# Graph-attention phase: compare split between engines, single-sided softmax scaling, matmul unit order in the first and last half-pairs, reordered start-up

A Trainium2 kernel in raw Bass, reviewed for correctness before it was run.

## The reference

~~~python
import numpy as np
import jax
import jax.numpy as jnp
def _softmax(x, axis=-1):
    return jax.nn.softmax(x, axis=axis)
def _gelu(x):
    return jax.nn.gelu(x, approximate=True)
def _silu(x):
    return jax.nn.silu(x)
def _sigmoid(x):
    return jax.nn.sigmoid(x)
def _layernorm(x, axis=-1, eps=1e-05):
    m = jnp.mean(x, axis=axis, keepdims=True)
    v = jnp.var(x, axis=axis, keepdims=True)
    return (x - m) / jnp.sqrt(v + eps)
def _scatter_add(tgt, idx, src, axis=0):
    return tgt.at[idx].add(src)
def _segment_sum(src, seg, n):
    return jax.ops.segment_sum(src, seg, n)
kernel_name = 'mk_adj_ffn_d1_adj_r2_b1c21b'
def setup_inputs(seed: int=0):
    np.random.seed(seed)
    _w = jnp.asarray
    def _rec_inputs():
        import jax
        import jax.numpy as jnp
        _gk = jax.random.key(seed)
        x = -0.0002928 + 1 * jax.random.normal(jax.random.fold_in(_gk, 1), (2048, 512), jnp.float32)
        _a = jax.random.bernoulli(jax.random.fold_in(_gk, 2), 0.0078125, (2048, 2048))
        _a = jnp.logical_or(_a, jnp.swapaxes(_a, -1, -2))
        _a = jnp.logical_or(_a, jnp.eye(2048, dtype=bool))
        _af = _a.astype(jnp.float32)
        adj = _af
        return (x, adj)
    x, adj = _rec_inputs()
    def _L0_gnn_setup():
        import jax, jax.numpy as jnp
        import numpy as np
        N = 2048
        D_IN = 512
        H = 16
        DH = D_IN // H
        ALPHA = 0.2
        MASK_VAL = -65500.0
        key = jax.random.key(seed)
        ks = jax.random.split(key, 7)
        x = jax.random.normal(ks[0], (N, D_IN), dtype=jnp.float32)
        adj = jax.random.randint(ks[1], (N, N), 0, 2).astype(jnp.float32)
        s = 1.0 / np.sqrt(D_IN)
        W_seq = jax.random.normal(ks[2], (D_IN, D_IN), dtype=jnp.float32) * s
        a1 = jax.random.normal(ks[3], (DH,), dtype=jnp.float32) / np.sqrt(DH)
        a2 = jax.random.normal(ks[4], (DH,), dtype=jnp.float32) / np.sqrt(DH)
        W_out = jax.random.normal(ks[5], (D_IN, D_IN), dtype=jnp.float32) * s
        b_out = jax.random.normal(ks[6], (D_IN,), dtype=jnp.float32) * 0.01
        return {'x': x, 'adj': adj, 'W_seq': W_seq, 'a1': a1, 'a2': a2, 'W_out': W_out, 'b_out': b_out}
    _L0_gnn_all = _L0_gnn_setup()
    _L0_gnn_in = {k: v for k, v in _L0_gnn_all.items() if k in ('W_seq', 'a1', 'a2', 'W_out', 'b_out')}
    del _L0_gnn_all
    def _L0_ffn_setup():
        import jax, jax.numpy as jnp
        import numpy as np
        MICRO_BATCHES = 2
        TOP_K = 2
        LN_EPS = 1e-05
        B, S, D = (4, 2048, 512)
        E = 8
        DFF = 4 * D
        def _layernorm(x, g, b):
            mu = jnp.mean(x, axis=-1, keepdims=True)
            var = jnp.mean(jnp.square(x - mu), axis=-1, keepdims=True)
            return (x - mu) * jax.lax.rsqrt(var + LN_EPS) * g + b
        key = jax.random.key(seed)
        ks = jax.random.split(key, 12)
        sd = 1.0 / np.sqrt(D)
        sf = 1.0 / np.sqrt(DFF)
        return {'x': jax.random.normal(ks[0], (B, S, D), dtype=jnp.float32), 'ln_g': jnp.ones((D,), jnp.float32), 'ln_b': jnp.zeros((D,), jnp.float32), 'attn_w': jax.random.normal(ks[1], (D, D), jnp.float32) * sd, 'attn_b': jnp.zeros((D,), jnp.float32), 'gate_w': jax.random.normal(ks[2], (D, E), jnp.float32) * sd, 'w1': jax.random.normal(ks[3], (E, D, DFF), jnp.float32) * sd, 'b1': jnp.zeros((E, DFF), jnp.float32), 'w2': jax.random.normal(ks[4], (E, DFF, D), jnp.float32) * sf, 'b2': jnp.zeros((E, D), jnp.float32), 'next_w': jax.random.normal(ks[5], (D, D), jnp.float32) * sd, 'next_b': jnp.zeros((D,), jnp.float32)}
    _L0_ffn_all = _L0_ffn_setup()
    _L0_ffn_in = {k: v for k, v in _L0_ffn_all.items() if k in ('ln_g', 'ln_b', 'attn_w', 'attn_b', 'gate_w', 'w1', 'b1', 'w2', 'b2', 'next_w', 'next_b')}
    del _L0_ffn_all
    return {'x': x, 'adj': adj, 'L0_gnn_W_seq': _L0_gnn_in['W_seq'], 'L0_gnn_a1': _L0_gnn_in['a1'], 'L0_gnn_a2': _L0_gnn_in['a2'], 'L0_gnn_W_out': _L0_gnn_in['W_out'], 'L0_gnn_b_out': _L0_gnn_in['b_out'], 'L0_ffn_ln_g': _L0_ffn_in['ln_g'], 'L0_ffn_ln_b': _L0_ffn_in['ln_b'], 'L0_ffn_attn_w': _L0_ffn_in['attn_w'], 'L0_ffn_attn_b': _L0_ffn_in['attn_b'], 'L0_ffn_gate_w': _L0_ffn_in['gate_w'], 'L0_ffn_w1': _L0_ffn_in['w1'], 'L0_ffn_b1': _L0_ffn_in['b1'], 'L0_ffn_w2': _L0_ffn_in['w2'], 'L0_ffn_b2': _L0_ffn_in['b2'], 'L0_ffn_next_w': _L0_ffn_in['next_w'], 'L0_ffn_next_b': _L0_ffn_in['next_b']}
def reference(x, adj, L0_gnn_W_seq, L0_gnn_a1, L0_gnn_a2, L0_gnn_W_out, L0_gnn_b_out, L0_ffn_ln_g, L0_ffn_ln_b, L0_ffn_attn_w, L0_ffn_attn_b, L0_ffn_gate_w, L0_ffn_w1, L0_ffn_b1, L0_ffn_w2, L0_ffn_b2, L0_ffn_next_w, L0_ffn_next_b):
    import jax
    import jax.numpy as jnp
    def _L0_gnn_ref(x, adj, W_seq, a1, a2, W_out, b_out):
        import jax, jax.numpy as jnp
        import numpy as np
        N = 2048
        D_IN = 512
        H = 16
        DH = D_IN // H
        ALPHA = 0.2
        MASK_VAL = -65500.0
        seq = (x @ W_seq).reshape(N, H, DH)
        score1 = jnp.einsum('nhd,d->hn', seq, a1)
        score2 = jnp.einsum('nhd,d->hn', seq, a2)
        scores = score1[:, :, None] + score2[:, None, :]
        scores = jax.nn.leaky_relu(scores, negative_slope=ALPHA)
        scores = scores + (1.0 - adj)[None, :, :] * MASK_VAL
        attn = jax.nn.softmax(scores, axis=-1)
        hidden = jnp.einsum('hij,jhd->ihd', attn, seq).reshape(N, D_IN)
        hidden = hidden @ W_out + b_out
        return jax.nn.elu(hidden)
    def _L0_ffn_ref(x, ln_g, ln_b, attn_w, attn_b, gate_w, w1, b1, w2, b2, next_w, next_b):
        import jax, jax.numpy as jnp
        import numpy as np
        MICRO_BATCHES = 2
        TOP_K = 2
        LN_EPS = 1e-05
        B, S, D = (4, 2048, 512)
        E = 8
        DFF = 4 * D
        def _layernorm(x, g, b):
            mu = jnp.mean(x, axis=-1, keepdims=True)
            var = jnp.mean(jnp.square(x - mu), axis=-1, keepdims=True)
            return (x - mu) * jax.lax.rsqrt(var + LN_EPS) * g + b
        Bx, Sx, Dx = x.shape
        N = Bx * Sx
        x_flat = x.reshape(N, Dx)
        x_attn = _layernorm(x_flat, ln_g, ln_b) @ attn_w + attn_b + x_flat
        logits = x_attn @ gate_w
        _ = jax.lax.top_k(logits, TOP_K)
        tpe = N // (MICRO_BATCHES * E)
        g = x_attn.reshape(MICRO_BATCHES, E, tpe, Dx)
        h = jax.nn.gelu(jnp.einsum('metd,edf->metf', g, w1) + b1[None, :, None, :], approximate=False)
        y = jnp.einsum('metf,efd->metd', h, w2) + b2[None, :, None, :]
        out = jax.nn.gelu(y @ next_w + next_b, approximate=False)
        return out.reshape(Bx, Sx, Dx)
    x = x + _L0_gnn_ref(_layernorm(x, axis=-1), adj, L0_gnn_W_seq, L0_gnn_a1, L0_gnn_a2, L0_gnn_W_out, L0_gnn_b_out)
    x = x + _L0_ffn_ref(_layernorm(x, axis=-1)[None], L0_ffn_ln_g, L0_ffn_ln_b, L0_ffn_attn_w, L0_ffn_attn_b, L0_ffn_gate_w, L0_ffn_w1, L0_ffn_b1, L0_ffn_w2, L0_ffn_b2, L0_ffn_next_w, L0_ffn_next_b)[0]
    return x
_drawn_inputs = setup_inputs
def setup_inputs(seed=0):
    import zlib
    import numpy as np
    out = dict(_drawn_inputs(seed))
    spreads = {'L0_ffn_ln_g': (1.0, 0.2),
     'L0_ffn_ln_b': (0.0, 0.1),
     'L0_ffn_attn_b': (0.0, 0.1),
     'L0_ffn_b1': (0.0, 0.1),
     'L0_ffn_b2': (0.0, 0.1),
     'L0_ffn_next_b': (0.0, 0.1)}
    factors = {'L0_gnn_b_out': 6.052}
    for name, (base, spread) in spreads.items():
        noise = np.random.default_rng([zlib.crc32(name.encode()), seed]).standard_normal(out[name].shape)
        drawn = base * np.exp(spread * noise) if base else spread * noise
        out[name] = jnp.asarray(drawn.astype(out[name].dtype))
    for name, factor in factors.items():
        out[name] = (out[name] * factor).astype(out[name].dtype)
    return out
~~~

## The kernel before

This version passed the check below.

Parts that the change does not touch are left out, as marked.

~~~python
from contextlib import ExitStack
import concourse.bass as bass
from concourse import mybir
F32 = mybir.dt.float32
F16 = mybir.dt.float16
BF16 = mybir.dt.bfloat16
F8 = mybir.dt.float8e4
U8 = mybir.dt.uint8
U32 = mybir.dt.uint32
ALU = mybir.AluOpType
ACT = mybir.ActivationFunctionType
AX = mybir.AxisListType
P = 128
N = 2048
D = 512
H = 16
DH = D // H
V1 = DH + 1
T = N // P
K = D // P
E = 8
F = 2048
FT = F // P
HALF = N // 2
PAIRS = H // 2
VEC = E * K + 2 * K
EPS = 1e-5
WS = 2.0 ** 10
XS = 2.0 ** 8
HS = 2.0 ** 6
KAPPA = 2.0 ** 10
BIG = 2.0 ** 100
NEG1 = 184.0
POS1 = 56.0
DVE_CMP = {(0, 1), (1, 1), (2, 1)}
def gat_moe_kernel(nc, x, adj, w_seq, a1, a2, w_out, b_out, ln_g, ln_b, attn_w, attn_b, w1, b1,
                   w2, b2, next_w, next_b, out):
    ctx = ExitStack()
    with ctx:
        def sb(name, shape, dt):
            return ctx.enter_context(nc.sbuf_tensor(name, shape, dt))
        def sem(name):
            return ctx.enter_context(nc.semaphore(name))
        def view(region, start, dt, *dims):
# ... lines 45 to 71 left out
        mask_u32 = view(region_m, 0, U32, T, N // 4)
        wseq_f = view(region_x, 0, F32, K, D)
        wother_f = view(region_x, 8192, F32, K * D)
        xn0 = [view(region_x, 16384 + 2048 * u, F32, D) for u in range(2)]
        xnT_hi = [view(region_x, 20480 + 2048 * u, F16, K, P) for u in range(2)]
        xnT_lo = [view(region_x, 21504 + 2048 * u, F16, K, P) for u in range(2)]
        s1T = view(region_x, 24832, F32, N)
        wa_f = view(region_x, 33280, F32, K, 2, H)
        wa_hi = view(region_x, 33792, F16, K, 2 * H)
        wa_lo = view(region_x, 34048, F16, K, 2 * H)
        a_row = view(region_x, 34304, F32, 2, DH)
        s12 = view(region_e, 0, F32, T, 2 * H)
        su = view(region_e, 2048, F32, T, H)
        st_a = view(region_e, 3072, F32, T, H)
        st_c = view(region_e, 4096, F32, T, H)
        g_u8 = [view(region_g, 32768 * b, U8, T, 2, HALF) for b in range(2)]
        g_f8 = [view(region_g, 32768 * b, F8, T, 2, HALF) for b in range(2)]
        g_u32 = [view(region_g, 32768 * b, U32, T, 2, HALF // 4) for b in range(2)]
        seqv = view(region_s, 0, F32, T, H * V1)
        s1_row = [view(region_x, 8192 * b, F32, 2, HALF) for b in range(2)]
        w_att = [view(region_x, 16384 + 8448 * b, F16, T, 2, 4 * V1) for b in range(2)]
        w_prod = view(region_x, 33280, F32, T // 2, 2, 2 * V1)
        acc_lo = [view(region_e, 2112 * g, F32, 4, 2, 2 * V1) for g in range(2)]
        acc_s = [view(region_e, 4224 + 2112 * g, F32, 4, 2, 2 * V1) for g in range(2)]
        thr = view(region_c, 0, F32, PAIRS, 2, T, 2)
        e_b = view(region_c, 2048, F32, T, H)
        e_d = view(region_c, 3072, F32, T, H)
        a_c = view(region_c, 4096, F32, T, H, 2)
        thr_now = [sb(f"thr_now{b}", [P, 2, T, 2], F32) for b in range(2)]
        wpart_hi = [view(region_g, 8192 * c, F16, 4, D) for c in range(8)]
        wpart_lo = [view(region_g, 8192 * c + 4096, F16, 4, D) for c in range(8)]
        h_hi = view(region_m, 0, F16, FT, 256)
        h_lo = view(region_m, 8192, F16, FT, 256)
        parts = [(view(region_m, 16384 + 4096 * i, F16, K, 256),
                  view(region_m, 18432 + 4096 * i, F16, K, 256)) for i in range(4)]
        (hidT_hi, hidT_lo), (xlT_hi, xlT_lo), (xaT_hi, xaT_lo), (yT_hi, yT_lo) = parts
        w_stage = [view(region_x, 8192 * s, F32, 4, D) for s in range(2)]
# ... lines 109 to 138 left out
        s1T_dram = nc.dram_tensor("s1T_dram", (H, N), F32, kind="Internal").ap()
        ps = ctx.enter_context(nc.psum_tensor("ps", [P, 8, 512], F32))
# ... lines 141 to 182 left out
        og_ready, out_ready, out_stored = sem("og_ready"), sem("out_ready"), sem("out_stored")
        def settle(eng):
            eng.nop(nofuse=True)
        def wait(eng, semaphore, value):
# ... lines 187 to 193 left out
                one(2 * i, 0)
                one(2 * i + 1, 1)
            for t in range(last, stop):
                one(t, t % 2)
        def is_tile(t):
            return not isinstance(t, int) or 0 <= t < T
        block = ctx.enter_context(nc.Block())
        @block.sync
        def _(sp):
            for i in range(4):
                if i == 1:
                    sp.dma_start(wseq_f, w_seq.rearrange("(k p) n -> p k n", p=P)).then_inc(wseq_in, 16)
                    sp.dma_start(a_row[:, 0, :], a1.partition_broadcast(P)).then_inc(a_in, 16)
                    sp.dma_start(a_row[:, 1, :], a2.partition_broadcast(P)).then_inc(a_in, 16)
                sp.dma_start(x_all[:, 4 * i:4 * i + 4, :], x_t[:, 4 * i:4 * i + 4, :]).then_inc(x_in[i], 16)
            for u in range(2):
                sp.dma_start(adj_f[u], adj_t[:, u, :]).then_inc(adj_in[u], 16)
            with sp.Fori(1, T // 2) as i:
                for u in range(2):
                    sp.wait_ge(adj_cast, 2 * i + u - 1)
                    sp.dma_start(adj_f[u], adj_t[:, 2 * i + u, :]).then_inc(adj_in[u], 16)
            def load_s1_row(q, b):
                sp.dma_start(s1_row[b], s1T_dram[bass.ds(2 * q, 2), b * HALF:(b + 1) * HALF]
                             .partition_broadcast(P)).then_inc(s1_row_in[b], 16)
            sp.wait_ge(s1T_out, 16)
            sp.wait_ge(wother_step, 9)
            for b in range(2):
                load_s1_row(0, b)
            with sp.Fori(1, PAIRS) as q:
                for b in range(2):
                    sp.wait_ge(act_cmp, 16 * q + 8 * b - 8)
                    sp.wait_ge(dve_cmp, 16 * q + 8 * b - 8)
                    load_s1_row(q, b)
            sp.wait_ge(act_cmp, 16 * PAIRS)
            sp.wait_ge(dve_cmp, 16 * PAIRS)
            def load_chunk(e, c, first=False):
                if not first:
                    sp.wait_ge(wlo_done, 8 * e + c - 1)
                src = w1_c[:, e, c] if c < 4 else w2_c[:, e, c - 4]
                sp.dma_start(w_stage[c % 2], src).then_inc(w_in[c % 2], 16)
            for c in range(8):
                load_chunk(0, c, first=(c < 2))
                if c == 5:
                    sp.wait_ge(num_done, 4 * PAIRS)
                    for row, src in ((bout_row, b_out), (battn_row, attn_b), (bnext_row, next_b)):
                        sp.dma_start(row, src.partition_broadcast(P)).then_inc(rows_in, 16)
                    sp.dma_start(x_res, x_e[:, :, 0, :]).then_inc(x_res_in, 16)
            with sp.Fori(1, E) as e:
                for c in range(8):
                    load_chunk(e, c)
                    if c == 0:
                        sp.wait_ge(xl_lo_done, e)
                        sp.dma_start(x_res, x_e[:, :, e, :]).then_inc(x_res_in, 16)
        @block.gpsimd
        def _(pool):
# ... lines 249 to 259 left out
            pool.wait_ge(ident_made, 5)
            def inverse_root(cols, n, root):
                pool.tensor_scalar(ln_v[:, cols], mv[:, cols, 1], EPS, 1.0, ALU.add, ALU.mult).then_inc(root, 1)
                pool.wait_ge(root, n + 1)
                settle(pool)
                pool.tensor_tensor(ln_r[:, cols], ln_v[:, cols], minus_half[:, cols], ALU.pow).then_inc(root, 1)
            for i in range(4):
                pool.wait_ge(ln_step, 2 * i + 2)
                inverse_root(slice(4 * i, 4 * i + 4), 2 * i, ln_root)
            for i, w in enumerate((w_out, attn_w, next_w)):
# ... lines 270 to 275 left out
                pool.wait_ge(wother_in, 16 * (i + 1))
                pool.tensor_scalar(wother_f, wother_f, WS, 1.0, ALU.mult, ALU.mult).then_inc(wother_step, 1)
                pool.wait_ge(wother_step, 3 * i + 1)
                pool.tensor_copy(flat_hi, wother_f).then_inc(wother_step, 1)
                pool.wait_ge(wother_step, 3 * i + 2)
                pool.tensor_tensor(flat_lo, wother_f, flat_hi, ALU.subtract).then_inc(wother_step, 1)
            pool.wait_ge(sT_evac, T)
            pool.dma_start(s1T_dram, s1T[0:H, :]).then_inc(s1T_out, 16)
            pool.wait_ge(smax_done, 1)
            pool.partition_all_reduce(smax_all[:, :], smax[:, :], P, bass.bass_isa.ReduceOp.max)\
                .then_inc(smax_all_done, 1)
            def step(e, ffn=True, ahead=True):
                if ahead:
                    for norm in range(2):
# ... lines 290 to 302 left out
        def _(pe):
# ... lines 304 to 309 left out
            pe.transpose(ps[:, 7, 0:P], b1_rows, ident[:, :])
            pe.transpose(ps[:, 7, P:P + VEC], vec_rows[0:VEC], ident[0:VEC, 0:VEC]).then_inc(cols_turned, 1)
            def turn_adjacency(t, u):
                wait(pe, adj_bin, t + 1)
# ... lines 314 to 337 left out
            def turn_s1(t, u):
                wait(pe, s_evac, t + 1)
                pe.transpose(ps[0:H, 4 + u, P:2 * P], s1_now[u][:, :], ident[:, :]).then_inc(sT_done, 1)
            def setup(t, u):
                if is_tile(t - 2):
# ... lines 343 to 345 left out
                if is_tile(t + 1):
                    turn_rows(t + 1, 1 - u)
                if isinstance(t, int) and t == 0:
                    pe.wait_ge(wseq_lo_done, 1)
                    pe.wait_ge(wa_step, 6)
                if is_tile(t):
                    scores_and_values(t, u)
            pe.wait_ge(cols_evac, 3)
            over_tiles(pe, setup, -1, T + 2)
            def pair(q, wb, first=False):
                w = w_att[wb]
                pe.wait_ge(w_ready, 2 * q + 2)
                for b in range(2):
                    for g in range(2):
                        group = 4 * q + 2 * b + g
                        if not (first and b == 0):
                            pe.wait_ge(acc_free, group - 1)
                        else:
                            pe.wait_ge(mask_act, T)
                            pe.wait_ge(mask_dve, T)
                            pe.wait_ge(coef_step, 9)
                        for c in range(T // 2):
                            if g == 0:
                                pe.wait_ge(g_ready, 16 * q + 8 * b + c + 1)
                            if g == 0 or c == 0:
                                settle(pe)
                            for j in (2 * c, 2 * c + 1):
                                for a in range(4):
                                    acc = ps[:, 4 * g + a, 0:8 * V1]
                                    cols = slice((4 * g + a) * P, (4 * g + a + 1) * P)
                                    for hh in range(2):
                                        last_g = pe.matmul(acc[:, hh * 4 * V1:(hh + 1) * 4 * V1],
                                                           g_f8[b][:, j, hh, cols], w[:, j, hh, :],
                                                           start=(j == 0 and hh == 0), stop=False,
                                                           skip_group_check=True)
                                    rows = slice(b * HALF + (4 * g + a) * P, b * HALF + (4 * g + a + 1) * P)
                                    last_m = pe.matmul(acc.rearrange("p (x k c) -> p x k c", k=2, c=V1)[:, :, 1, :],
                                                       mask_f8[:, j, rows],
                                                       w[:, j].rearrange("p h (x k c) -> p (h x) k c", k=2, c=V1)[:, :, 1, :],
                                                       start=False, stop=(j == T - 1), skip_group_check=True)
                            if g == 1:
                                last_g.then_inc(g_free, 1)
                        last_m.then_inc(acc_done, 1)
            pair(0, 0, first=True)
            pair(1, 1)
            with pe.Fori(0, PAIRS // 2 - 1) as i:
                pair(2 * i + 2, 0)
                pair(2 * i + 3, 1)
            def transpose_rows(src, n, ready, count, first=False):
                pe.wait_ge(ready, count)
                if not first:
                    pe.wait_ge(tr_free, n)
                for k in range(K):
                    for u in range(2):
                        last = pe.transpose(ps_tr[:, k, u * P:(u + 1) * P], src[:, u, k * P:(k + 1) * P], ident[:, :])
                last.then_inc(tr_done, 1)
            def project(a_hi, a_lo, b_hi, b_lo, done):
# ... lines 403 to 407 left out
                last.then_inc(done, 1)
            def w1_tiles(e, fp, first=False):
                c = fp // 2
                if fp % 2 == 0:
# ... lines 412 to 421 left out
                last.then_inc(h_done, 1)
            def w2_tiles(e, c, ds, first):
                if ds[0] == 0:
                    pe.wait_ge(wlo_done, 8 * e + c + 5)
# ... lines 426 to 435 left out
            def next_rows(e):
# ... lines 437 to 443 left out
                last.then_inc(nx_done, 1)
            def step(e, ffn=True, ahead=True, first=False):
                n = e + 1
                if ffn:
# ... lines 448 to 477 left out
                if ffn:
# ... lines 479 to 482 left out
                    next_rows(e)
            pe.wait_ge(acc_free, 4 * PAIRS)
            pe.wait_ge(wother_step, 9)
            step(-1, ffn=False)
# ... lines 487 to 491 left out
        def _(act):
            act.wait_ge(wseq_in, 16)
            act.activation(wseq_hi, wseq_f, ACT.Copy, scale=WS).then_inc(wseq_hi_done, 1)
            def cast(t, u):
                wait(act, adj_in[u], 16 * (t // 2 + 1) if isinstance(t, int) else 8 * (t - u) + 16)
                wait(act, adjT_b, t - 1)
                act.activation(adj_b[u], adj_f[u], ACT.Copy, accum_out=rowsum[:, u:u + 1]).then_inc(adj_cast, 1)
# ... lines 499 to 503 left out
            def setup(t, u):
# ... lines 505 to 511 left out
                    cast(t + 2, u)
                if is_tile(t):
                    wait(act, adjT_b, t + 1)
                    act.activation(mask_u8[:, 8:16, bass.ds(t * P, P)], ps_adjT[1], ACT.Copy, scale=NEG1)\
                        .then_inc(mask_act, 1)
            over_tiles(act, setup, -2, T + 2)
            act.wait_ge(coef_step, 3)
            act.activation(e_b, su, ACT.Exp).then_inc(exp_done, 1)
            act.activation(e_d, su, ACT.Exp, scale=0.2).then_inc(exp_done, 1)
            act.wait_ge(coef_step, 6)
            act.activation(a_c[:, :, :, 0], st_a, ACT.Exp).then_inc(exp_done, 1)
            act.activation(a_c[:, :, :, 1], st_c, ACT.Exp).then_inc(exp_done, 1)
            def copy_low(q, b, g):
                group = 4 * q + 2 * b + g
                act.wait_ge(acc_done, group + 1)
                act.activation(acc_lo[g], ps[:, 4 * g:4 * g + 4, 0:8 * V1]
                               .rearrange("p a (h x c) -> p a h x c", h=2, x=2)[:, :, :, 1, :], ACT.Copy)\
                    .then_inc(lo_copied, 1)
            def compare_unit(q, b, tb, evac, free):
                act.wait_ge(s1_row_in[b], 16 * (q + 1))
                for c in range(T // 2):
                    if evac and c in (0, 4):
                        copy_low(q - 1, b, c // 4)
                    if free:
                        act.wait_ge(g_free, 16 * (q - 1) + 8 * b + c + 1)
                    if free or c == 0:
                        settle(act)
                    for j in (2 * c, 2 * c + 1):
                        for hh in range(2):
                            if (j % 4, hh) not in DVE_CMP:
                                last = act.activation(g_f8[b][:, j, hh, :], s1_row[b][:, hh, :], ACT.Sigmoid,
                                                      bias=thr_now[tb][:, 1, j, hh:hh + 1], scale=BIG,
                                                      saturate=False)
                    last.then_inc(act_cmp, 1)
            def pair(q, tb, evac=True):
                act.wait_ge(thr_ready, q + 1)
                for b in range(2):
                    compare_unit(q, b, tb, evac, evac)
            act.wait_ge(adjT_b, T)
            pair(0, 0, evac=False)
            pair(1, 1)
            with act.Fori(0, PAIRS // 2 - 1) as i:
                pair(2 * i + 2, 0)
                pair(2 * i + 3, 1)
            def split_chunk(e, c, first=False):
                act.wait_ge(w_in[c % 2], 16 * (4 * e + c // 2 + 1))
                if first:
                    act.wait_ge(acc_done, 4 * PAIRS - 2 if c < 4 else 4 * PAIRS)
                elif c < 4:
                    act.wait_ge(h_done, 8 * (e - 1) + 2 * c + 2)
                else:
                    act.wait_ge(y_done, 5 * (e - 1) + (c - 3 if c < 7 else 5))
                act.activation(wpart_hi[c], w_stage[c % 2], ACT.Copy, scale=WS).then_inc(whi_done, 1)
            def transposed_hi(dst, n):
                act.wait_ge(tr_done, n + 1)
                act.activation(dst, ps_tr, ACT.Copy, scale=XS).then_inc(tr_hi, 1)
            def gelu(e, fp, first=False):
                act.wait_ge(h_done, 8 * e + fp + 1)
                if not (first and fp < 2):
# ... lines 571 to 575 left out
                last.then_inc(h_gelu, 1)
            def step(e, ffn=True, ahead=True, first=False):
                n = e + 1
                if ffn:
# ... lines 580 to 588 left out
                if ahead:
                    if ffn:
                        split_chunk(n, 1)
                    act.wait_ge(z_ready, n + 1)
                    act.activation(en, z, ACT.Exp).then_inc(en_ready, 1)
                if ffn:
                    gelu(e, 4)
# ... lines 596 to 619 left out
            for c in range(4):
                split_chunk(0, c, first=True)
            copy_low(PAIRS - 1, 1, 0)
            copy_low(PAIRS - 1, 1, 1)
            step(-1, ffn=False)
            step(0, first=True)
            with act.Fori(1, E - 1) as e:
                step(e)
            step(E - 1, ahead=False)
        @block.vector
        def _(dve):
            for i in range(4):
                dve.wait_ge(x_in[i], 16)
                for t in range(4 * i, 4 * i + 4):
                    last = dve.bn_stats(stats[:, t, :], x_all[:, t, :])
                last.then_inc(ln_step, 1)
                dve.wait_ge(ln_step, 2 * i + 1)
                for t in range(4 * i, 4 * i + 4):
                    last = dve.bn_aggr(mv[:, t, :], stats[:, t, :])
                last.then_inc(ln_step, 1)
            dve.wait_ge(wseq_hi_done, 1)
            dve.scalar_tensor_tensor(wseq_lo, wseq_f, WS, wseq_hi, ALU.mult, ALU.subtract).then_inc(wseq_lo_done, 1)
            dve.wait_ge(a_in, 32)
            for i in range(2):
                dve.tensor_tensor(wa_prod, wseq_f.rearrange("p k (h c) -> p (k h) c", c=DH),
                                  a_row[:, i:i + 1, :].to_broadcast([P, K * H, DH]), ALU.mult).then_inc(wa_step, 1)
                dve.wait_ge(wa_step, 2 * i + 1)
                dve.tensor_reduce(wa_f[:, :, i, :], wa_prod.rearrange("p (k h) c -> p k h c", h=H), AX.X, ALU.add)\
                    .then_inc(wa_step, 1)
                dve.wait_ge(wa_step, 2 * i + 2)
            wa_flat, wah_flat, wal_flat = (wa_f.rearrange("p k i h -> p (k i h)"),
                                           wa_hi.rearrange("p k c -> p (k c)"), wa_lo.rearrange("p k c -> p (k c)"))
            dve.tensor_scalar(wah_flat, wa_flat, WS, None, ALU.mult).then_inc(wa_step, 1)
            dve.wait_ge(wa_step, 5)
            dve.scalar_tensor_tensor(wal_flat, wa_flat, WS, wah_flat, ALU.mult, ALU.subtract).then_inc(wa_step, 1)
            dve.memset(seqv[:, :, DH::V1], 1.0)
            dve.wait_ge(cols_turned, 1)
            dve.tensor_copy(b1_col[:, :, :].rearrange("p e f -> p (e f)"), ps[:, 7, 0:P]).then_inc(cols_evac, 1)
            dve.tensor_scalar(vec_col[:, 0:E * K], ps[:, 7, P:P + E * K], HS, None, ALU.mult).then_inc(cols_evac, 1)
            dve.tensor_copy(vec_col[:, E * K:VEC], ps[:, 7, P + E * K:P + VEC]).then_inc(cols_evac, 1)
            def normal_rows(t, u):
                if isinstance(t, int) and t == 0:
                    dve.wait_ge(ln_root, 8)
                wait(dve, xT_done, t - 1)
                mean = mv[:, bass.ds(t, 1), 0:1].rearrange("p a b -> p (a b)")
                dve.tensor_scalar(xn0[u], x_all[:, bass.ds(t, 1), :].rearrange("p t d -> p (t d)"), mean,
                                  ln_r[:, bass.ds(t, 1)], ALU.subtract, ALU.mult).then_inc(xn_ready, 1)
            def setup(t, u):
                if is_tile(t + 2):
# ... lines 669 to 673 left out
                if is_tile(t):
                    wait(dve, adjT_a, t + 1)
                    dve.tensor_scalar(mask_u8[:, 0:8, bass.ds(t * P, P)], ps_adjT[0], NEG1, None, ALU.mult)\
                        .then_inc(mask_dve, 1)
                if is_tile(t + 1):
                    wait(dve, lonely_done, t + 2)
# ... lines 680 to 686 left out
                if is_tile(t - 1):
# ... lines 688 to 690 left out
                    dve.tensor_scalar(s12[:, bass.ds(t - 1, 1), :].rearrange("p t h -> p (t h)"),
                                      ps[:, 5 - u, 0:2 * H], 1.0 / (WS * XS), None, ALU.mult).then_inc(s_evac, 1)
                    wait(dve, seq_done, t)
                    dve.tensor_scalar(seqv[:, bass.ds(t - 1, 1), :].rearrange("p t (h c) -> p (t h) c", c=V1)[:, :, 0:DH],
                                      ps[:, 3 - u, :].rearrange("p (h c) -> p h c", c=DH),
                                      1.0 / (WS * XS), None, ALU.mult).then_inc(seq_evac, 1)
            over_tiles(dve, setup, -2, T + 1)
            dve.wait_ge(s_evac, T)
            s1, s2 = s12[:, :, 0:H], s12[:, :, H:2 * H]
            dve.tensor_reduce(smax[:, :], s2.rearrange("p t h -> p h t"), AX.X, ALU.max).then_inc(smax_done, 1)
            by_pair = s2.rearrange("p t (q h) -> p t q h", h=2)
            for kind, factor in ((0, -1.0), (1, BIG)):
                dve.tensor_scalar(thr[:, :, kind].rearrange("p q t h -> p t q h"), by_pair, factor, None, ALU.mult)\
                    .then_inc(coef_step, 1)
            dve.wait_ge(smax_all_done, 1)
            top = smax_all[:, :].unsqueeze(1).to_broadcast([P, T, H])
            dve.tensor_tensor(su, s2, top, ALU.subtract).then_inc(coef_step, 1)
            dve.tensor_tensor(st_a, s1, top, ALU.add).then_inc(coef_step, 1)
            dve.wait_ge(coef_step, 4)
            dve.tensor_scalar(st_c, st_a, -0.8, 0.0, ALU.mult, ALU.min).then_inc(coef_step, 1)
            dve.wait_ge(coef_step, 5)
            dve.tensor_scalar(st_a, st_a, 0.8, 0.0, ALU.mult, ALU.min).then_inc(coef_step, 1)
            dve.wait_ge(exp_done, 2)
            dve.tensor_scalar(e_b, e_b, KAPPA, None, ALU.mult).then_inc(coef_step, 1)
            dve.tensor_scalar(e_d, e_d, -KAPPA, None, ALU.mult).then_inc(coef_step, 1)
            dve.wait_ge(seq_evac, T)
            dve.wait_ge(coef_step, 8)
            dve.wait_ge(exp_done, 4)
            dve.tensor_copy(rden[:, :, :], s12[:, 0:2, 0:H]).then_inc(coef_step, 1)
            def make_w(q, wb, first=False):
                dve.tensor_copy(thr_now[wb][:, :, :, :].rearrange("p k t h -> p (k t h)"),
                                thr[:, bass.ds(q, 1)].rearrange("p q k t h -> p (q k t h)")).then_inc(thr_ready, 1)
                for jb in range(2):
                    js = slice(8 * jb, 8 * jb + 8)
                    if not first or jb:
                        dve.wait_ge(w_ready, 2 * q + jb)
                    v = seqv[:, js, bass.ds(2 * q * V1, 2 * V1)].rearrange("p t (h c) -> p t h c", c=V1)
                    for kind, coef in ((0, e_b), (1, e_d)):
                        f = coef[:, js, bass.ds(2 * q, 2)].unsqueeze(3).to_broadcast([P, 8, 2, V1])
                        dve.tensor_tensor(w_prod[:, :, :, kind * V1:(kind + 1) * V1], v, f, ALU.mult)\
                            .then_inc(w_prod_step, 1)
# ... lines 732 to 734 left out
                    dve.wait_ge(w_prod_step, 6 * q + 3 * jb + 3)
                    dve.tensor_tensor(lo, w_prod, hi, ALU.subtract).then_inc(w_ready, 1)
            def acc_add(q, b, g):
                group = 4 * q + 2 * b + g
                dve.wait_ge(lo_copied, group + 1)
                dve.tensor_tensor(acc_s[g], ps[:, 4 * g:4 * g + 4, 0:8 * V1]
                                  .rearrange("p a (h x c) -> p a h x c", h=2, x=2)[:, :, :, 0, :],
                                  acc_lo[g], ALU.add).then_inc(acc_free, 1)
            def acc_scale(q, b, g):
                group = 4 * q + 2 * b + g
                dve.wait_ge(acc_free, group + 1)
                s = acc_s[g].rearrange("p a h (k c) -> p a (h k) c", c=V1)
                t0 = 8 * b + 4 * g
                coef = a_c[:, t0:t0 + 4].rearrange("p t h k -> p t (h k)")[:, :, bass.ds(4 * q, 4)]
                dve.tensor_tensor(s, s, coef.unsqueeze(3).to_broadcast([P, 4, 4, V1]), ALU.mult)\
                    .then_inc(acc_scaled, 1)
            def acc_sum(q, b, g):
                group = 4 * q + 2 * b + g
                dve.wait_ge(acc_scaled, group + 1)
                t0 = 8 * b + 4 * g
                dst = seqv[:, t0:t0 + 4, bass.ds(2 * q * V1, 2 * V1)].rearrange("p t (h c) -> p t h c", c=V1)
                dve.tensor_tensor(dst, acc_s[g][:, :, :, 0:V1], acc_s[g][:, :, :, V1:2 * V1], ALU.add)\
                    .then_inc(num_done, 1)
            def mask_chunk(q, b, c):
# ... lines 759 to 761 left out
                m = mask_u32[:, 2 * c:2 * c + 2, b * HALF // 4:(b + 1) * HALF // 4]
                dve.tensor_tensor(g, g, m.unsqueeze(2).to_broadcast([P, 2, 2, HALF // 4]), ALU.bitwise_and)\
                    .then_inc(g_ready, 1)
            def unit(q, b, tb, evac):
                dve.wait_ge(s1_row_in[b], 16 * (q + 1))
                for c in range(T // 2):
                    if evac and c % 4 < 3:
                        (acc_add, acc_scale, acc_sum)[c % 4](q - 1, b, c // 4)
                    if evac:
                        dve.wait_ge(g_free, 16 * (q - 1) + 8 * b + c + 1)
                    for j in (2 * c, 2 * c + 1):
                        for hh in range(2):
                            if (j % 4, hh) in DVE_CMP:
                                last = dve.tensor_scalar(g_u8[b][:, j, hh, :], s1_row[b][:, hh, :],
                                                         thr_now[tb][:, 0, j, hh:hh + 1], POS1, ALU.is_gt, ALU.mult)
                    last.then_inc(dve_cmp, 1)
                    if c:
                        mask_chunk(q, b, c - 1)
                mask_chunk(q, b, T // 2 - 1)
            def pair(q, wb, evac=True):
                make_w(q, wb, first=not evac)
                for b in range(2):
                    unit(q, b, wb, evac)
            dve.wait_ge(mask_act, T)
            dve.wait_ge(mask_dve, T)
            pair(0, 0, evac=False)
            pair(1, 1)
            with dve.Fori(0, PAIRS // 2 - 1) as i:
                pair(2 * i + 2, 0)
                pair(2 * i + 3, 1)
            rows = seqv.rearrange("p (u t) c -> p u t c", u=2)
            def tiles(e, n=H * V1):
                return rows[:, :, bass.ds(e, 1), 0:n].rearrange("p u t c -> p u (t c)")
            def split_chunk(n, c):
                dve.wait_ge(whi_done, 8 * n + c + 1)
                dve.scalar_tensor_tensor(wpart_lo[c], w_stage[c % 2], WS, wpart_hi[c], ALU.mult, ALU.subtract)\
                    .then_inc(wlo_done, 1)
            def transposed_lo(dst, hi, n):
                flat = "p k c -> p (k c)"
                dve.wait_ge(tr_hi, n)
                dve.scalar_tensor_tensor(dst.rearrange(flat), ps_tr.rearrange(flat), XS, hi.rearrange(flat),
                                         ALU.mult, ALU.subtract).then_inc(tr_free, 1)
            def hidden(e):
                num = tiles(e).rearrange("p u (h c) -> p u h c", c=V1)
# ... lines 806 to 810 left out
            def elu_in(e):
                dve.wait_ge(mo_done, e + 1)
                dve.scalar_tensor_tensor(z, ps_mm, 1.0 / (WS * XS), bout_row.unsqueeze(1).to_broadcast([P, 2, D]),
                                         ALU.mult, ALU.add).then_inc(mo_free, 1)
                dve.wait_ge(mo_free, e + 1)
                dve.tensor_scalar(xn, z, 0.0, None, ALU.max).then_inc(z_ready, 1)
            def elu_out(e):
                dve.wait_ge(en_ready, e + 1)
                dve.scalar_tensor_tensor(z, en, 1.0, xn, ALU.min, ALU.add).then_inc(elu_step, 1)
                dve.wait_ge(elu_step, 2 * e + 1)
                dve.wait_ge(x_res_in, 16 * (e + 1))
                x1 = tiles(e, D)
                dve.scalar_tensor_tensor(x1, z, -1.0, x_res, ALU.add, ALU.add).then_inc(elu_step, 1)
                dve.wait_ge(elu_step, 2 * e + 2)
                statistics(x1, 5 * e)
# ... lines 826 to 853 left out
            def gain_lo(e):
                dve.wait_ge(xl_hi_done, e + 1)
                dve.scalar_tensor_tensor(xlT_lo, xl, XS, xlT_hi, ALU.mult, ALU.subtract).then_inc(xl_lo_done, 1)
            def dense_out(e):
                dve.wait_ge(ma_done, e + 1)
                dve.scalar_tensor_tensor(z, ps_mm, 1.0 / (WS * XS), battn_row.unsqueeze(1).to_broadcast([P, 2, D]),
                                         ALU.mult, ALU.add).then_inc(ma_free, 1)
                dve.wait_ge(ma_free, e + 1)
                dve.tensor_tensor(z, z, xn, ALU.add).then_inc(xa_ready, 1)
            def split_h(e, fp, first):
                dve.wait_ge(h_gelu, 8 * e + fp + 1)
# ... lines 865 to 869 left out
                dve.scalar_tensor_tensor(h_lo[:, pair_of], h_f[fp % 2], HS, h_hi[:, pair_of],
                                         ALU.mult, ALU.subtract).then_inc(hlo_done, 1)
            def y_out(e, kk, first):
                dve.wait_ge(y_done, 5 * e + 4 + kk)
# ... lines 874 to 882 left out
                dve.wait_ge(yhi_done, 2 * e + kk + 1)
                dve.tensor_tensor(yT_lo[:, ks], y_f[:, ks], yT_hi[:, ks], ALU.subtract).then_inc(ylo_done, 1)
            def next_out(e):
                dve.wait_ge(nx_done, e + 1)
                dve.scalar_tensor_tensor(y_rows, ps_mm, 1.0 / (WS * HS), bnext_row.unsqueeze(1).to_broadcast([P, 2, D]),
                                         ALU.mult, ALU.add).then_inc(nx_free, 1)
            def residual_out(e):
                dve.wait_ge(og_ready, e + 1)
                dve.tensor_tensor(y_rows, y_rows, tiles(e, D), ALU.add).then_inc(out_ready, 1)
            def step(e, ffn=True, ahead=True, first=False):
                n = e + 1
                if ahead and ffn:
# ... lines 895 to 959 left out
            last_sum(1, 0)
            dve.wait_ge(num_done, 4 * PAIRS - 1)
            hidden(0)
            last_sum(1, 1)
# ... lines 964 to 969 left out
_USED = ["x", "adj", "L0_gnn_W_seq", "L0_gnn_a1", "L0_gnn_a2", "L0_gnn_W_out", "L0_gnn_b_out",
         "L0_ffn_ln_g", "L0_ffn_ln_b", "L0_ffn_attn_w", "L0_ffn_attn_b", "L0_ffn_w1", "L0_ffn_b1",
         "L0_ffn_w2", "L0_ffn_b2", "L0_ffn_next_w", "L0_ffn_next_b"]
def kernel(**inputs):
# ... lines 974 to 978 left out
    for name in _USED:
        a = _np.ascontiguousarray(inputs[name])
        arrays[f"in_{name}"] = a
        args.append(nc.dram_tensor(f"in_{name}", a.shape, mybir.dt.from_np(a.dtype), kind="ExternalInput").ap())
    out = nc.dram_tensor("out_rows", (N, D), F32, kind="ExternalOutput").ap()
# ... lines 984 to 987 left out
~~~

## The change

The change shortens the attention phase. It drops the per-row factor on the positive branch and scales only the negative branch by `c_row`, since a row whose largest score is negative has an empty positive sum. The first and last matmul units run both bank groups chunk by chunk (`unit_at_once`), so PE can follow the compares at the start and finish sooner at the end. One compare moves from VectorE to ScalarE, the pair loops are peeled as 0, 1–6 and 7, and the weight work is started before the row statistics.

~~~diff
--- before.py
+++ after.py
@@ -31,9 +31,9 @@
 KAPPA = 2.0 ** 10
 BIG = 2.0 ** 100
 NEG1 = 184.0
 POS1 = 56.0
-DVE_CMP = {(0, 1), (1, 1), (2, 1)}
+DVE_CMP = {(b, j, 1) for b in range(2) for j in range(T) if j % 4 < 3} - {(1, 13, 1)}
 def gat_moe_kernel(nc, x, adj, w_seq, a1, a2, w_out, b_out, ln_g, ln_b, attn_w, attn_b, w1, b1,
                    w2, b2, next_w, next_b, out):
     ctx = ExitStack()
     with ctx:
@@ -81,10 +81,9 @@
         wa_lo = view(region_x, 34048, F16, K, 2 * H)
         a_row = view(region_x, 34304, F32, 2, DH)
         s12 = view(region_e, 0, F32, T, 2 * H)
         su = view(region_e, 2048, F32, T, H)
-        st_a = view(region_e, 3072, F32, T, H)
-        st_c = view(region_e, 4096, F32, T, H)
+        st_c = view(region_e, 3072, F32, T, H)
         g_u8 = [view(region_g, 32768 * b, U8, T, 2, HALF) for b in range(2)]
         g_f8 = [view(region_g, 32768 * b, F8, T, 2, HALF) for b in range(2)]
         g_u32 = [view(region_g, 32768 * b, U32, T, 2, HALF // 4) for b in range(2)]
         seqv = view(region_s, 0, F32, T, H * V1)
@@ -95,9 +94,9 @@
         acc_s = [view(region_e, 4224 + 2112 * g, F32, 4, 2, 2 * V1) for g in range(2)]
         thr = view(region_c, 0, F32, PAIRS, 2, T, 2)
         e_b = view(region_c, 2048, F32, T, H)
         e_d = view(region_c, 3072, F32, T, H)
-        a_c = view(region_c, 4096, F32, T, H, 2)
+        c_row = view(region_c, 4096, F32, T, H)
         thr_now = [sb(f"thr_now{b}", [P, 2, T, 2], F32) for b in range(2)]
         wpart_hi = [view(region_g, 8192 * c, F16, 4, D) for c in range(8)]
         wpart_lo = [view(region_g, 8192 * c + 4096, F16, 4, D) for c in range(8)]
         h_hi = view(region_m, 0, F16, FT, 256)
@@ -199,13 +198,12 @@
             return not isinstance(t, int) or 0 <= t < T
         block = ctx.enter_context(nc.Block())
         @block.sync
         def _(sp):
+            sp.dma_start(wseq_f, w_seq.rearrange("(k p) n -> p k n", p=P)).then_inc(wseq_in, 16)
+            sp.dma_start(a_row[:, 0, :], a1.partition_broadcast(P)).then_inc(a_in, 16)
+            sp.dma_start(a_row[:, 1, :], a2.partition_broadcast(P)).then_inc(a_in, 16)
             for i in range(4):
-                if i == 1:
-                    sp.dma_start(wseq_f, w_seq.rearrange("(k p) n -> p k n", p=P)).then_inc(wseq_in, 16)
-                    sp.dma_start(a_row[:, 0, :], a1.partition_broadcast(P)).then_inc(a_in, 16)
-                    sp.dma_start(a_row[:, 1, :], a2.partition_broadcast(P)).then_inc(a_in, 16)
                 sp.dma_start(x_all[:, 4 * i:4 * i + 4, :], x_t[:, 4 * i:4 * i + 4, :]).then_inc(x_in[i], 16)
             for u in range(2):
                 sp.dma_start(adj_f[u], adj_t[:, u, :]).then_inc(adj_in[u], 16)
             with sp.Fori(1, T // 2) as i:
@@ -351,47 +349,62 @@
                 if is_tile(t):
                     scores_and_values(t, u)
             pe.wait_ge(cols_evac, 3)
             over_tiles(pe, setup, -1, T + 2)
-            def pair(q, wb, first=False):
-                w = w_att[wb]
-                pe.wait_ge(w_ready, 2 * q + 2)
-                for b in range(2):
+            def chunk(b, w, g, c):
+                for j in (2 * c, 2 * c + 1):
+                    for a in range(4):
+                        acc = ps[:, 4 * g + a, 0:8 * V1]
+                        cols = slice((4 * g + a) * P, (4 * g + a + 1) * P)
+                        for hh in range(2):
+                            last_g = pe.matmul(acc[:, hh * 4 * V1:(hh + 1) * 4 * V1],
+                                               g_f8[b][:, j, hh, cols], w[:, j, hh, :],
+                                               start=(j == 0 and hh == 0), stop=False,
+                                               skip_group_check=True)
+                        rows = slice(b * HALF + (4 * g + a) * P, b * HALF + (4 * g + a + 1) * P)
+                        last_m = pe.matmul(acc.rearrange("p (x k c) -> p x k c", k=2, c=V1)[:, :, 1, :],
+                                           mask_f8[:, j, rows],
+                                           w[:, j].rearrange("p h (x k c) -> p (h x) k c", k=2, c=V1)[:, :, 1, :],
+                                           start=False, stop=(j == T - 1), skip_group_check=True)
+                return last_g, last_m
+            def unit(q, b, w, banks_used=True):
+                for g in range(2):
+                    if banks_used:
+                        pe.wait_ge(acc_free, 4 * q + 2 * b + g - 1)
+                    for c in range(T // 2):
+                        if g == 0:
+                            pe.wait_ge(g_ready, 16 * q + 8 * b + c + 1)
+                        if g == 0 or c == 0:
+                            settle(pe)
+                        last_g, last_m = chunk(b, w, g, c)
+                        if g == 1:
+                            last_g.then_inc(g_free, 1)
+                    last_m.then_inc(acc_done, 1)
+            def unit_at_once(q, b, w, banks_used=True):
+                if banks_used:
+                    pe.wait_ge(acc_free, 4 * q + 2 * b)
+                for c in range(T // 2):
+                    pe.wait_ge(g_ready, 16 * q + 8 * b + c + 1)
+                    settle(pe)
                     for g in range(2):
-                        group = 4 * q + 2 * b + g
-                        if not (first and b == 0):
-                            pe.wait_ge(acc_free, group - 1)
-                        else:
-                            pe.wait_ge(mask_act, T)
-                            pe.wait_ge(mask_dve, T)
-                            pe.wait_ge(coef_step, 9)
-                        for c in range(T // 2):
-                            if g == 0:
-                                pe.wait_ge(g_ready, 16 * q + 8 * b + c + 1)
-                            if g == 0 or c == 0:
-                                settle(pe)
-                            for j in (2 * c, 2 * c + 1):
-                                for a in range(4):
-                                    acc = ps[:, 4 * g + a, 0:8 * V1]
-                                    cols = slice((4 * g + a) * P, (4 * g + a + 1) * P)
-                                    for hh in range(2):
-                                        last_g = pe.matmul(acc[:, hh * 4 * V1:(hh + 1) * 4 * V1],
-                                                           g_f8[b][:, j, hh, cols], w[:, j, hh, :],
-                                                           start=(j == 0 and hh == 0), stop=False,
-                                                           skip_group_check=True)
-                                    rows = slice(b * HALF + (4 * g + a) * P, b * HALF + (4 * g + a + 1) * P)
-                                    last_m = pe.matmul(acc.rearrange("p (x k c) -> p x k c", k=2, c=V1)[:, :, 1, :],
-                                                       mask_f8[:, j, rows],
-                                                       w[:, j].rearrange("p h (x k c) -> p (h x) k c", k=2, c=V1)[:, :, 1, :],
-                                                       start=False, stop=(j == T - 1), skip_group_check=True)
-                            if g == 1:
-                                last_g.then_inc(g_free, 1)
-                        last_m.then_inc(acc_done, 1)
-            pair(0, 0, first=True)
-            pair(1, 1)
+                        last_g, last_m = chunk(b, w, g, c)
+                        if c == T // 2 - 1:
+                            last_m.then_inc(acc_done, 1)
+                    last_g.then_inc(g_free, 1)
+            pe.wait_ge(mask_act, T)
+            pe.wait_ge(mask_dve, T)
+            pe.wait_ge(coef_step, 8)
+            pe.wait_ge(w_ready, 2)
+            unit_at_once(0, 0, w_att[0], banks_used=False)
+            unit(0, 1, w_att[0])
             with pe.Fori(0, PAIRS // 2 - 1) as i:
-                pair(2 * i + 2, 0)
-                pair(2 * i + 3, 1)
+                for q, wb in ((2 * i + 1, 1), (2 * i + 2, 0)):
+                    pe.wait_ge(w_ready, 2 * q + 2)
+                    for b in range(2):
+                        unit(q, b, w_att[wb])
+            pe.wait_ge(w_ready, 2 * PAIRS)
+            unit(PAIRS - 1, 0, w_att[1])
+            unit_at_once(PAIRS - 1, 1, w_att[1])
             def transpose_rows(src, n, ready, count, first=False):
                 pe.wait_ge(ready, count)
                 if not first:
                     pe.wait_ge(tr_free, n)
@@ -517,11 +530,10 @@
             over_tiles(act, setup, -2, T + 2)
             act.wait_ge(coef_step, 3)
             act.activation(e_b, su, ACT.Exp).then_inc(exp_done, 1)
             act.activation(e_d, su, ACT.Exp, scale=0.2).then_inc(exp_done, 1)
-            act.wait_ge(coef_step, 6)
-            act.activation(a_c[:, :, :, 0], st_a, ACT.Exp).then_inc(exp_done, 1)
-            act.activation(a_c[:, :, :, 1], st_c, ACT.Exp).then_inc(exp_done, 1)
+            act.wait_ge(coef_step, 5)
+            act.activation(c_row, st_c, ACT.Exp).then_inc(exp_done, 1)
             def copy_low(q, b, g):
                 group = 4 * q + 2 * b + g
                 act.wait_ge(acc_done, group + 1)
                 act.activation(acc_lo[g], ps[:, 4 * g:4 * g + 4, 0:8 * V1]
@@ -537,9 +549,9 @@
                     if free or c == 0:
                         settle(act)
                     for j in (2 * c, 2 * c + 1):
                         for hh in range(2):
-                            if (j % 4, hh) not in DVE_CMP:
+                            if (b, j, hh) not in DVE_CMP:
                                 last = act.activation(g_f8[b][:, j, hh, :], s1_row[b][:, hh, :], ACT.Sigmoid,
                                                       bias=thr_now[tb][:, 1, j, hh:hh + 1], scale=BIG,
                                                       saturate=False)
                     last.then_inc(act_cmp, 1)
@@ -548,12 +560,12 @@
                 for b in range(2):
                     compare_unit(q, b, tb, evac, evac)
             act.wait_ge(adjT_b, T)
             pair(0, 0, evac=False)
-            pair(1, 1)
             with act.Fori(0, PAIRS // 2 - 1) as i:
+                pair(2 * i + 1, 1)
                 pair(2 * i + 2, 0)
-                pair(2 * i + 3, 1)
+            pair(PAIRS - 1, 1)
             def split_chunk(e, c, first=False):
                 act.wait_ge(w_in[c % 2], 16 * (4 * e + c // 2 + 1))
                 if first:
                     act.wait_ge(acc_done, 4 * PAIRS - 2 if c < 4 else 4 * PAIRS)
@@ -627,19 +639,9 @@
                 step(e)
             step(E - 1, ahead=False)
         @block.vector
         def _(dve):
-            for i in range(4):
-                dve.wait_ge(x_in[i], 16)
-                for t in range(4 * i, 4 * i + 4):
-                    last = dve.bn_stats(stats[:, t, :], x_all[:, t, :])
-                last.then_inc(ln_step, 1)
-                dve.wait_ge(ln_step, 2 * i + 1)
-                for t in range(4 * i, 4 * i + 4):
-                    last = dve.bn_aggr(mv[:, t, :], stats[:, t, :])
-                last.then_inc(ln_step, 1)
-            dve.wait_ge(wseq_hi_done, 1)
-            dve.scalar_tensor_tensor(wseq_lo, wseq_f, WS, wseq_hi, ALU.mult, ALU.subtract).then_inc(wseq_lo_done, 1)
+            dve.wait_ge(wseq_in, 16)
             dve.wait_ge(a_in, 32)
             for i in range(2):
                 dve.tensor_tensor(wa_prod, wseq_f.rearrange("p k (h c) -> p (k h) c", c=DH),
                                   a_row[:, i:i + 1, :].to_broadcast([P, K * H, DH]), ALU.mult).then_inc(wa_step, 1)
@@ -651,8 +653,19 @@
                                            wa_hi.rearrange("p k c -> p (k c)"), wa_lo.rearrange("p k c -> p (k c)"))
             dve.tensor_scalar(wah_flat, wa_flat, WS, None, ALU.mult).then_inc(wa_step, 1)
             dve.wait_ge(wa_step, 5)
             dve.scalar_tensor_tensor(wal_flat, wa_flat, WS, wah_flat, ALU.mult, ALU.subtract).then_inc(wa_step, 1)
+            dve.wait_ge(wseq_hi_done, 1)
+            dve.scalar_tensor_tensor(wseq_lo, wseq_f, WS, wseq_hi, ALU.mult, ALU.subtract).then_inc(wseq_lo_done, 1)
+            for i in range(4):
+                dve.wait_ge(x_in[i], 16)
+                for t in range(4 * i, 4 * i + 4):
+                    last = dve.bn_stats(stats[:, t, :], x_all[:, t, :])
+                last.then_inc(ln_step, 1)
+                dve.wait_ge(ln_step, 2 * i + 1)
+                for t in range(4 * i, 4 * i + 4):
+                    last = dve.bn_aggr(mv[:, t, :], stats[:, t, :])
+                last.then_inc(ln_step, 1)
             dve.memset(seqv[:, :, DH::V1], 1.0)
             dve.wait_ge(cols_turned, 1)
             dve.tensor_copy(b1_col[:, :, :].rearrange("p e f -> p (e f)"), ps[:, 7, 0:P]).then_inc(cols_evac, 1)
             dve.tensor_scalar(vec_col[:, 0:E * K], ps[:, 7, P:P + E * K], HS, None, ALU.mult).then_inc(cols_evac, 1)
@@ -704,19 +717,17 @@
                     .then_inc(coef_step, 1)
             dve.wait_ge(smax_all_done, 1)
             top = smax_all[:, :].unsqueeze(1).to_broadcast([P, T, H])
             dve.tensor_tensor(su, s2, top, ALU.subtract).then_inc(coef_step, 1)
-            dve.tensor_tensor(st_a, s1, top, ALU.add).then_inc(coef_step, 1)
+            dve.tensor_tensor(st_c, s1, top, ALU.add).then_inc(coef_step, 1)
             dve.wait_ge(coef_step, 4)
-            dve.tensor_scalar(st_c, st_a, -0.8, 0.0, ALU.mult, ALU.min).then_inc(coef_step, 1)
-            dve.wait_ge(coef_step, 5)
-            dve.tensor_scalar(st_a, st_a, 0.8, 0.0, ALU.mult, ALU.min).then_inc(coef_step, 1)
+            dve.tensor_scalar(st_c, st_c, -0.8, 0.0, ALU.mult, ALU.min).then_inc(coef_step, 1)
             dve.wait_ge(exp_done, 2)
             dve.tensor_scalar(e_b, e_b, KAPPA, None, ALU.mult).then_inc(coef_step, 1)
             dve.tensor_scalar(e_d, e_d, -KAPPA, None, ALU.mult).then_inc(coef_step, 1)
             dve.wait_ge(seq_evac, T)
-            dve.wait_ge(coef_step, 8)
-            dve.wait_ge(exp_done, 4)
+            dve.wait_ge(coef_step, 7)
+            dve.wait_ge(exp_done, 3)
             dve.tensor_copy(rden[:, :, :], s12[:, 0:2, 0:H]).then_inc(coef_step, 1)
             def make_w(q, wb, first=False):
                 dve.tensor_copy(thr_now[wb][:, :, :, :].rearrange("p k t h -> p (k t h)"),
                                 thr[:, bass.ds(q, 1)].rearrange("p q k t h -> p (q k t h)")).then_inc(thr_ready, 1)
@@ -742,12 +753,12 @@
                                   acc_lo[g], ALU.add).then_inc(acc_free, 1)
             def acc_scale(q, b, g):
                 group = 4 * q + 2 * b + g
                 dve.wait_ge(acc_free, group + 1)
-                s = acc_s[g].rearrange("p a h (k c) -> p a (h k) c", c=V1)
+                s = acc_s[g][:, :, :, V1:2 * V1]
                 t0 = 8 * b + 4 * g
-                coef = a_c[:, t0:t0 + 4].rearrange("p t h k -> p t (h k)")[:, :, bass.ds(4 * q, 4)]
-                dve.tensor_tensor(s, s, coef.unsqueeze(3).to_broadcast([P, 4, 4, V1]), ALU.mult)\
+                coef = c_row[:, t0:t0 + 4, bass.ds(2 * q, 2)]
+                dve.tensor_tensor(s, s, coef.unsqueeze(3).to_broadcast([P, 4, 2, V1]), ALU.mult)\
                     .then_inc(acc_scaled, 1)
             def acc_sum(q, b, g):
                 group = 4 * q + 2 * b + g
                 dve.wait_ge(acc_scaled, group + 1)
@@ -770,9 +781,9 @@
                     if evac:
                         dve.wait_ge(g_free, 16 * (q - 1) + 8 * b + c + 1)
                     for j in (2 * c, 2 * c + 1):
                         for hh in range(2):
-                            if (j % 4, hh) in DVE_CMP:
+                            if (b, j, hh) in DVE_CMP:
                                 last = dve.tensor_scalar(g_u8[b][:, j, hh, :], s1_row[b][:, hh, :],
                                                          thr_now[tb][:, 0, j, hh:hh + 1], POS1, ALU.is_gt, ALU.mult)
                     last.then_inc(dve_cmp, 1)
                     if c:
@@ -784,12 +795,12 @@
                     unit(q, b, wb, evac)
             dve.wait_ge(mask_act, T)
             dve.wait_ge(mask_dve, T)
             pair(0, 0, evac=False)
-            pair(1, 1)
             with dve.Fori(0, PAIRS // 2 - 1) as i:
+                pair(2 * i + 1, 1)
                 pair(2 * i + 2, 0)
-                pair(2 * i + 3, 1)
+            pair(PAIRS - 1, 1)
             rows = seqv.rearrange("p (u t) c -> p u t c", u=2)
             def tiles(e, n=H * V1):
                 return rows[:, :, bass.ds(e, 1), 0:n].rearrange("p u t c -> p u (t c)")
             def split_chunk(n, c):
~~~

## The check

The check is the build for the chip, then a run in the instruction-level simulator with its race detector on. The run must end, and the outputs must be finite and agree with the reference within bounds. The ways it can end:

A. it passes
B. a data race: two accesses to the same memory (SBUF, PSUM or DRAM) that nothing orders, a PSUM bank conflict among them
C. a semaphore race: a wait that different increments can meet, or an increment or clear that is not ordered with a wait and can change what the wait sees
D. deadlock or hang: instructions wait on each other for ever, whether the build finds the cycle, the simulator stops, or the run times out
E. NaN or inf turns up in an output or on the way
F. wrong values: finite, but they differ from the reference by more than the check allows
G. a read of memory that was never written or still holds another tile's data, or an access out of bounds
H. the build refuses the kernel: no space, an operand or instruction that the hardware rules do not allow, or a check of the builder such as low-precision accumulation
I. the chip stops the program with an error

## The review, before the run

**Scaling algebra, the riskiest numerics.** The old factors were a = exp(min(0.8·st, 0)) and c = exp(min(-0.8·st, 0)), with st = s1 + max s2.
- For st ≥ 0, a was already 1.
- For st < 0, every s1 + s2 is negative, so every compare gives 0 and the `0:V1` half is a sum of zeros. Dropping a leaves the result unchanged.
- The clamp in `tensor_scalar(st_c, st_c, -0.8, 0.0, ALU.mult, ALU.min)` is therefore still right, and exp stays at or below 1.
- `acc_s[g][:, :, :, V1:2 * V1]` is [P,4,2,V1]. `c_row[:, t0:t0 + 4, bass.ds(2 * q, 2)]` broadcasts to the same shape, in the form `make_w` already uses.

**`coef_step` and `exp_done`.**
- Increments of `coef_step`: two thresholds (2), su (3), add (4), in-place st_c (5), e_b and e_d (7), rden copy (8).
- ACT waits 3 then 5, DVE waits 4 then 7, PE waits 8. All match.
- `exp_done` reaches 3 and DVE waits 3. DVE reaches 5 without waiting on `exp_done`, so there is no cycle.

**Reuse of region_e.** `st_c` at 3072–4096 lies under `acc_lo[1]` (2112–4224). ACT writes that only after `acc_done`. PE starts after `coef_step` 8, which follows `exp_done` 3, so every reader is finished.

**PSUM banks.**
- `unit` waits `acc_free` ≥ group−1, as before.
- `unit_at_once(7, 1)` waits 4·7+2 = 30, so groups 28 and 29 are out of all eight banks before groups 30 and 31 start.
- For (0,0), the waits on `mask_act`, `mask_dve`, `coef_step` 8 and `g_ready` cover the set-up readers of banks 4–7 too.
- Each bank still gets one `start` on its first matmul, and groups 0 and 1 use disjoint banks. The Trainium skill's PSUM page says a start clears bits only in its own bank, so interleaving the groups is harmless.

**`g_free`, `acc_done`, `g_ready`.**
- Each (q,b) gives 8 `g_free` increments in both forms. In `unit_at_once`, `last_g` belongs to g = 1, after the g = 0 reads of that chunk.
- `acc_done` rises for g = 0 and then g = 1 at c = 7, so the order of groups holds.
- `g_ready` is awaited for every chunk before use, and `settle` follows.

**Deadlock at the tail, the place that deserves the least trust.** Group 30 now needs `acc_free` 30 where it used to need 29.
- That means group 29 must be copied and added before any of group 30 runs.
- `copy_low(7,0,1)` needs `acc_done` 30, which PE reaches in `unit(PAIRS - 1, 0, …)`.
- ACT's visible first four `split_chunk` calls also wait only for 30. Their staging loads depend on compares and earlier low splits, not on group 30.
- The evacuation calls for (7,0) are in left-out lines, but counted semaphores force them ahead of (7,1).

**Deadlock at the head.** The q = 0 compares do not wait for PE's `g_free` or `acc_done`. `unit(0, 1, …)` needs `acc_free` 1 and 2, both from pair 1's first half. That half needs only `g_free` and `acc_done` from (0,0).

**Loops.** ACT, DVE and PE all run q = 0, then 2i+1 and 2i+2 for i in 0..2, then 7. Odd q uses buffer 1. `w_ready` is awaited at 2, 2q+2 and 16.

**Compare split.** For b = 1, c = 6, DVE still has j = 12, so `last` is fresh. Every other chunk has j%4 = 0 or 2. ACT has hh = 0 everywhere. The moved slice is protected by `g_free` later and by `thr_ready` on the first pass.

**Start-up.** DVE now waits `wseq_in` and `a_in` itself. `wa_step` still reaches 6, and `wseq_lo` still waits `wseq_hi_done`. `ln_step` counts are unchanged. `s1_row` overwrites `wseq_f` only through the chain from `wseq_lo_done` and `wa_step` to `s1T_out`. `wa_prod`'s placement is not shown. An alias with `x_all` would already have failed, because `x_all` is read again in `normal_rows`.

Chances: A 90%, B 2%, C 1%, D 3%, E 0.5%, F 2%, G 0.5%, H 1%, I 0%.
Forecast: A

## The result

The version passed the check.

## Which parts matter

Each of these was run through the same check:

- the change without its part at lines 552 to 655 (from `pair(1, 1)`) of the kernel before: passed the check

## Why

The version passed, and the run with one part left out decides only a little. With the new ACT loop and the new DVE start-up order taken out (lines 552 to 655), the version also passed. So neither of those two pieces is needed for the rest to hold. The rest was not run piece by piece, and what follows is read from the code.

**Pair loops.** ACT in its old form runs q = 0, 1, then (2,3), (4,5), (6,7). In its new form it runs 0, then (1,2), (3,4), (5,6), then 7. The sequence of q is the same, and odd q takes buffer 1 in both. The loops of different engines need not have the same cut; the left-out run shows this, with DVE and PE in the new cut and ACT in the old.

**Shorter coefficient chain.** `coef_step` gets 2 from `thr`, then su, the sum, the clamp, `e_b`, `e_d` and the rden copy: 8 in all. `pe.wait_ge(coef_step, 8)` is the last value. Left at 9, it would never be met. `exp_done` now ends at 3, and a DVE wait left at 4 would hang as well. Neither slip was run.

**One factor instead of two.** The old positive factor was exp(min(0.8·st, 0)), which differs from 1 only for st < 0. There s1 + s2 is at most st, so no compare is true and the `0:V1` sums are zero. The clamp in `tensor_scalar(st_c, st_c, -0.8, 0.0, ALU.mult, ALU.min)` still keeps the other factor at 1 for such rows. Without the clamp, exp(-0.8·st) would exceed 1 and could grow without bound.

**All eight banks at once.** `unit_at_once(PAIRS - 1, 1, ...)` waits for `acc_free` ≥ 4·7 + 2 = 30. That means groups 0 to 29 have been added out of PSUM before group 30 or 31 starts. The formula of `unit`, group − 1, would give 29 for group 30. Since group 31 now starts in the same chunk, banks 4 to 7 could have been overwritten while group 29 still sat there. For (0,0) there is no such wait, as in the version before; the first `g_ready` stands behind `s1T_out` and `sT_evac`, and the mask and coefficient waits cover the other set-up readers that are printed.

**Buffers of G.** In `unit_at_once`, `g_free` is put on `last_g` after the inner loop, so it belongs to g = 1, and the g = 0 reads of the chunk come earlier on PE. Put inside the loop over g, it would count 16 per unit and release chunks early. `acc_done` rises once for each g at c = 7, in group order.

**Moved compare.** Both engines test the same `DVE_CMP`, so (1, 13, 1) leaves DVE and enters ACT together. At b = 1, c = 6, DVE still has j = 12, so `last` is a fresh instruction.

**Start-up.** DVE now waits for `wseq_in` itself; before, `wseq_hi_done` implied it.

What the evidence does not settle: the calls that copy groups 28 and 29 and the place of `wa_prod` are in left-out lines, and only the passing runs, of this version and of the one before, vouch for them. Whether the change is faster is not shown.

## On a chip

The pass says nothing of speed, nor of how a real ScalarE treats `ACT.Sigmoid` at scale `BIG`, on which one more compare now depends; nothing shown settles this. The interleaved groups rest on a start clearing bits only in its own bank and the quadrants written, which the Trainium skill's page "PSUM — Partial Sum Buffer" reports as measured on trn2.

## The review in hindsight

The forecast of A was right. The deciding steps were the recount of `coef_step` to 8 and `exp_done` to 3, and the check that `unit_at_once(7, 1)` waits for 30, so groups 28 and 29 are out before any bank is started again. The argument for dropping the positive factor was also sound: for st < 0 the sum is zero.

One step reached a right conclusion with too short a reason: "counted semaphores force them ahead of (7,1)". Counts do not put the evacuation calls in order. The program order of ACT and DVE does; if that order were wrong, the counts would give a hang or let a wait pass for the wrong group. The calls are in left-out lines, so the review could not have read them. But the change leaves those lines alone and the version before passed with them, and the review could have rested the order on that. It did name this place as the least trusted.

## What to carry to other kernels

When a step is taken out of a counted chain, recount the total and every wait on it, since a wait above the new total never ends. When two groups that ran one after the other are interleaved, raise the reuse wait to cover the later group's banks, and place the release after the last reader of both. Loops on different engines need not be cut at the same trips, as the run with the old ACT loop shows; check that each engine still runs the same sequence of work with the same buffers and counts.
